# A change to a kernel

A Trainium2 kernel in Tile for eight cores. Each change is traced through the code before it is run; then its result is given, and at the end why.

## The kernel

This version passes the check below.

~~~python
from contextlib import ExitStack
import concourse.bass as bass
from concourse import dve_ops, mybir
F32 = mybir.dt.float32
BF = mybir.dt.bfloat16
HF = mybir.dt.float16
ALU = mybir.AluOpType
ACT = mybir.ActivationFunctionType
AX = mybir.AxisListType
I32 = mybir.dt.int32
ET = mybir.EngineType
GROUPS = [list(range(8))]
NT = 4
CAP = 96
def input_shard_spec():
    c8 = ("core_a", "core_b", "hbm")
    return {
        "x": (c8, None, None),
        "ctx_1024": (c8, None, None),
        "L1_ffn_W1": (c8, None, None),
        "L1_ffn_W2": (c8, None, None),
        "L1_ffn_W3": (c8, None, None),
    }
def kernel(tc, ins, outs):
    nc = tc.nc
    out = outs[0]
    ins = {k: v[:] for k, v in ins.items()}
    V, S, G, PE = nc.vector, nc.scalar, nc.gpsimd, nc.tensor
    pid = nc.vector.partition_id()
    with (
        tc.sbuf_pool(name="const", bufs=1) as cp,
        tc.sbuf_pool(name="work", bufs=2) as wp,
        ExitStack() as late,
    ):
        banks = ExitStack()
        pp = banks.enter_context(tc.psum_pool(name="ps", bufs=2))
        ap_ = banks.enter_context(tc.psum_pool(name="acc", bufs=4))
        def ps(shape=None, dt=F32):
            t = pp.tile([128, 2, 512], F32, name="ps", tag="ps")
            return t
        def acc():
            return ap_.tile([128, 512], F32, name="acc", tag="acc")
        def acc1():
            return ap_.tile([128, 1, 512], F32, name="acc", tag="acc")
        moe0 = ExitStack()
        mp = moe0.enter_context(tc.sbuf_pool(name="moe0", bufs=1, side="right"))
        pre = ExitStack()
        rp = pre.enter_context(tc.sbuf_pool(name="pre", bufs=1, side="right"))
        xb = rp.tile([128, NT, 256], BF, name="xb")
        nc.sync.dma_start(out=xb[:], in_=ins["x"][0].rearrange("(i p) d -> p i d", p=128))
        cb = rp.tile([128, NT, 256], BF, name="cb")
        nc.scalar.dma_start(out=cb[:], in_=ins["ctx_1024"][0].rearrange("(i p) d -> p i d", p=128))
        def load_k(name):
            t = cp.tile([128, 2, 256], BF, name=name)
            nc.sync.dma_start(out=t[:], in_=ins[name].rearrange("(p k) e -> p k e", k=2))
            return t
        def load_n(name, eng):
            t = cp.tile([128, 2, 256], BF, name=name)
            eng.dma_start(out=t[:], in_=ins[name].rearrange("(t p) e -> p t e", p=128))
            return t
        wk0 = load_k("L0_xattn_Wk")
        wq0 = load_k("L0_xattn_Wq")
        wv0 = load_k("L0_xattn_Wv")
        gx = cp.tile([128, 4], F32, name="gx")
        gb = cp.tile([128, 4], BF, name="gb")
        nc.scalar.dma_start(out=gb[:, 0:2], in_=ins["g_xattn"].unsqueeze(0).to_broadcast([128, 2]))
        nc.scalar.dma_start(out=gb[:, 2:4], in_=ins["g_ffn"].unsqueeze(0).to_broadcast([128, 2]))
        rw = cp.tile([64, 256], BF, name="rw")
        nc.sync.dma_start(out=rw[:], in_=ins["L0_ffn_router_weight"])
        ebias = cp.tile([128, 64], BF, name="ebias")
        nc.sync.dma_start(out=ebias[:], in_=ins["L0_ffn_expert_bias"].unsqueeze(0).to_broadcast([128, 64]))
        sw1 = mp.tile([128, 4, 256], BF, name="sw1")
        nc.sync.dma_start(out=sw1[:], in_=ins["L0_ffn_sw1"].rearrange("(t p) d -> p t d", p=128))
        sw2 = mp.tile([128, 2, 512], BF, name="sw2")
        nc.sync.dma_start(out=sw2[:], in_=ins["L0_ffn_sw2"].rearrange("(t p) f -> p t f", p=128))
        wq1 = load_n("L1_xattn_Wq", nc.scalar)
        wk1 = load_n("L1_xattn_Wk", nc.scalar)
        wv1 = load_n("L1_xattn_Wv", nc.scalar)
        wo1 = load_n("L1_xattn_Wo", nc.scalar)
        wg1 = cp.tile([8, 256], BF, name="wg1")
        nc.scalar.dma_start(out=wg1[:], in_=ins["L1_ffn_Wg"])
        bqp = cp.tile([128, 4], BF, name="bqp")
        bkp = cp.tile([128, 4], BF, name="bkp")
        G.memset(bqp[:], 0.0)
        G.memset(bkp[:], 0.0)
        for j in range(4):
            G.memset(bkp[32 * j:32 * j + 1, :], 1.0)
        with nc.allow_non_contiguous_dma("small bias"):
            for j in range(4):
                for t, nm in ((bqp, "L1_xattn_bq"), (bkp, "L1_xattn_bk")):
                    nc.sync.dma_start(
                        out=t[32 * j + 1:32 * j + 17, :],
                        in_=ins[nm].rearrange("(t j m) -> j m t", j=4, m=16)[j],
                    )
        bvb = cp.tile([128, 256], BF, name="bvb")
        nc.sync.dma_start(out=bvb[:], in_=ins["L1_xattn_bv"].unsqueeze(0).to_broadcast([128, 256]))
        w1e = mp.tile([128, 6, 256], BF, name="w1e")
        w3e = mp.tile([128, 6, 256], BF, name="w3e")
        for t, nm in ((w1e, "L1_ffn_W1"), (w3e, "L1_ffn_W3")):
            nc.scalar.dma_start(out=t[:, 0:5, :], in_=ins[nm][0, 0:640, :].rearrange("(t p) d -> p t d", p=128))
            nc.scalar.dma_start(out=t[0:64, 5, :], in_=ins[nm][0, 640:704, :])
        w2e = mp.tile([128, 2, 704], BF, name="w2e")
        nc.scalar.dma_start(out=w2e[:], in_=ins["L1_ffn_W2"][0].rearrange("(t p) h -> p t h", p=128))
        def load_chunk(c):
            s = slice(8 * c, 8 * c + 8)
            w1c = mp.tile([128, 8, 2, 128], BF, name="w1c", tag="w1c", bufs=8)
            w2c = mp.tile([128, 8, 256], BF, name="w2c", tag="w2c", bufs=8)
            nc.sync.dma_start(out=w1c[:], in_=ins["L0_ffn_w1"][s].rearrange("e (p k) f -> p e k f", k=2))
            nc.sync.dma_start(out=w2c[:], in_=ins["L0_ffn_w2"][s].rearrange("e f h -> f e h"))
            return w1c, w2c
        identf = cp.tile([128, 128], F32, name="identf")
        G.memset(identf[:], 1.0)
        G.affine_select(identf[:], identf[:], pattern=[[-1, 128]], compare_op=ALU.is_equal, fill=0.0, base=0, channel_multiplier=1)
        ident = cp.tile([128, 128], BF, name="ident")
        V.tensor_copy(ident[:], identf[:])
        identh = cp.tile([128, 128], HF, name="identh")
        V.tensor_copy(identh[:], identf[:])
        cmask = cp.tile([128, 128], F32, name="cmask")
        G.memset(cmask[:], 0.0)
        G.affine_select(cmask[:], cmask[:], pattern=[[-1, 128]], compare_op=ALU.is_ge, fill=-1e30, base=0, channel_multiplier=1)
        upper = cp.tile([128, 128], BF, name="upper")
        G.memset(upper[:], 1.0)
        G.affine_select(upper[:], upper[:], pattern=[[1, 128]], compare_op=ALU.is_gt, fill=0.0, base=0, channel_multiplier=-1)
        onesb = cp.tile([128, 128], BF, name="onesb")
        G.memset(onesb[:], 1.0)
        before = cp.tile([128, 8, 8], F32, name="before")
        G.memset(before[:], 1.0)
        G.affine_select(before[:], before[:], pattern=[[1, 8], [-1, 8]], compare_op=ALU.is_gt, fill=0.0, base=0, channel_multiplier=0)
        low3 = cp.tile([128, NT, 8], I32, name="low3")
        G.iota(low3[:], pattern=[[0, NT], [-1, 8]], base=7, channel_multiplier=0)
        mhalf = cp.tile([128, NT], F32, name="mhalf")
        G.memset(mhalf[:], -0.5)
        S.activation(gx[:], gb[:], ACT.Tanh)
        def transpose_to(dst, src, m, k=128, dt=BF, eng=None):
            p = ps()
            if dt == BF:
                pv = p[:].bitcast(BF) if hasattr(p[:], "bitcast") else p[:]
                pv = pv.rearrange("p a b -> p (a b)")[0:m, 0:k]
                PE.transpose(pv, src, ident[0:k, 0:k])
            else:
                pv = p[:].rearrange("p a b -> p (a b)")[0:m, 0:k]
                PE.transpose(pv, src, identf[0:k, 0:k])
            (eng or V).tensor_copy(dst, pv) if eng is not S else S.copy(dst, pv)
        def ps_bf(p):
            return p[:].rearrange("p a b -> p (a b)").bitcast(BF)
        ctxT = cp.tile([128, 2, 512], BF, name="ctxT")
        for k in range(2):
            p = acc1()
            pv = ps_bf(p)
            for i in range(NT):
                PE.transpose(pv[:, i * 128:(i + 1) * 128], cb[:, i, k::2], ident[:])
            V.tensor_copy(ctxT[:, k, :], pv[:, 0:512])
        xr = cp.tile([128, NT, 256], F32, name="xr")
        V.tensor_copy(xr[:], xb[:])
        def layernorm():
            xn = wp.tile([128, NT, 256], F32, name="xn", tag="xn", bufs=1)
            mv = wp.tile([128, NT, 2], F32, name="mv", tag="mv")
            rs = wp.tile([128, NT], F32, name="rs", tag="rs")
            st = wp.tile([128, NT, 6], F32, name="st", tag="st")
            for i in range(NT):
                V.bn_stats(st[:, i, :], xr[:, i, :])
                V.bn_aggr(mv[:, i, :], st[:, i, :])
            V.tensor_scalar(rs[:], mv[:, :, 1], 1e-5, None, op0=ALU.add)
            G.tensor_tensor(rs[:], rs[:], mhalf[:], op=ALU.pow)
            for i in range(NT):
                V.tensor_scalar(xn[:, i, :], xr[:, i, :], mv[:, i, 0:1], rs[:, i:i + 1], op0=ALU.subtract, op1=ALU.mult)
            return xn
        def ln_transposed(name, lo=False, pool=cp, rows=None):
            xn = layernorm()
            if rows is not None:
                S.copy(rows[:], xn[:])
            hi = pool.tile([128, 2, 512], HF, name=name)
            low = pool.tile([128, 2, 512], HF, name=name + "l") if lo else None
            for k in range(2):
                p = acc1()
                pf = p[:, 0, :]
                for i in range(NT):
                    PE.transpose(pf[:, i * 128:(i + 1) * 128], xn[:, i, k::2], identf[:])
                S.copy(hi[:, k, :], pf)
                if lo:
                    V.tensor_tensor(low[:, k, :], pf, hi[:, k, :], op=ALU.subtract)
            return hi, low
        kT = rp.tile([128, 2, 512], HF, name="kT0")
        for e in range(2):
            p = acc1()
            for k in range(2):
                PE.matmul(p[:, 0, :], wk0[:, k, e * 128:(e + 1) * 128], ctxT[:, k, :], start=k == 0, stop=k == 1)
            S.copy(kT[:, e, :], p[:, 0, :])
        v0 = rp.tile([128, NT, 256], HF, name="v0")
        for i in range(NT):
            p = acc1()
            for k in range(2):
                PE.matmul(p[:, 0, 0:256], ctxT[:, k, i * 128:(i + 1) * 128], wv0[:, k, :], start=k == 0, stop=k == 1)
            V.tensor_copy(v0[:, i, :], p[:, 0, 0:256])
        xT, _ = ln_transposed("xT0", pool=rp)
        qT = rp.tile([128, 2, 512], HF, name="qT0")
        for e in range(2):
            p = acc1()
            for k in range(2):
                PE.matmul(p[:, 0, :], wq0[:, k, e * 128:(e + 1) * 128], xT[:, k, :], start=k == 0, stop=k == 1)
            S.copy(qT[:, e, :], p[:, 0, :])
        for i in range(NT):
            n = (i + 1) * 128
            p = ps()
            sc = p[:, 0, 0:n]
            for e in range(2):
                PE.matmul(sc, qT[:, e, i * 128:n], kT[:, e, 0:n], start=e == 0, stop=e == 1)
            V.tensor_tensor(p[:, 0, n - 128:n], p[:, 0, n - 128:n], cmask[:], op=ALU.add)
            nm = wp.tile([128, 1], F32, name="nm", tag="nm")
            V.reduce_max(nm[:], sc, axis=AX.X)
            V.tensor_scalar(nm[:], nm[:], -0.0625, None, op0=ALU.mult)
            pr = wp.tile([128, 512], HF, name="pr", tag="pr")
            rsum = wp.tile([128, 1], F32, name="rsum", tag="rsum")
            S.activation(pr[:, 0:n], sc, ACT.Exp, bias=nm[:], scale=0.0625, accum_out=rsum[:])
            pt = acc1()
            ptv = ps_bf(pt).bitcast(HF)
            for j in range(i + 1):
                PE.transpose(ptv[:, j * 128:(j + 1) * 128], pr[:, j * 128:(j + 1) * 128], identh[:])
            pT = wp.tile([128, 512], HF, name="pT", tag="pT")
            V.tensor_copy(pT[:, 0:n], ptv[:, 0:n])
            o = acc()
            for j in range(i + 1):
                PE.matmul(o[:, 0:256], pT[:, j * 128:(j + 1) * 128], v0[:, j, :], start=j == 0, stop=j == i)
            rg = wp.tile([128, 1], F32, name="rg", tag="rg")
            V.reciprocal(rg[:], rsum[:])
            V.tensor_tensor(rg[:], rg[:], gx[:, 0:1], op=ALU.mult)
            V.scalar_tensor_tensor(xr[:, i, :], o[:, 0:256], rg[:], xr[:, i, :], op0=ALU.mult, op1=ALU.add)
        pre.close()
        gp = moe0.enter_context(tc.sbuf_pool(name="gate", bufs=1, side="right", reuse_waits="tile"))
        def transposed_weight(name, src, pad_cols):
            n = 512 if pad_cols else 256
            t = cp.tile([128, 2, n], BF, name=name)
            if pad_cols:
                G.memset(t[:], 0.0)
            for k in range(2):
                p = acc1()
                pv = ps_bf(p)
                for r in range(2):
                    PE.transpose(pv[:, r * 128:(r + 1) * 128], src[:, r, k::2], ident[:])
                if pad_cols:
                    dst = t[:, k, :].rearrange("p (h m) -> p h m", m=32)[:, :, 1:17]
                    V.tensor_copy(dst, pv[:, 0:256].rearrange("p (h m) -> p h m", m=16))
                else:
                    V.tensor_copy(t[:, k, :], pv[:, 0:256])
            return t
        def small_T(name, src, n):
            t = cp.tile([128, 2, n], BF, name=name)
            p = acc1()
            pv = ps_bf(p)
            for k in range(2):
                PE.transpose(pv[:, k * n:(k + 1) * n], src[:, k::2], ident[0:n, 0:n])
            V.tensor_copy(t[:], pv[:, 0:2 * n].rearrange("p (k n) -> p k n", k=2))
            return t
        rwT = small_T("rwT", rw, 64)
        wgT = small_T("wgT", wg1, 8)
        sw1T = mp.tile([128, 2, 512], BF, name="sw1T")
        for k in range(2):
            p = acc1()
            pv = ps_bf(p)
            for t in range(4):
                PE.transpose(pv[:, t * 128:(t + 1) * 128], sw1[:, t, k::2], ident[:])
            V.tensor_copy(sw1T[:, k, :], pv[:, 0:512])
        sw2T = mp.tile([128, 4, 256], BF, name="sw2T")
        for f in range(4):
            p = acc1()
            pv = ps_bf(p)
            for r in range(2):
                PE.transpose(pv[:, r * 128:(r + 1) * 128], sw2[:, r, f * 128:(f + 1) * 128], ident[:])
            V.tensor_copy(sw2T[:, f, :], pv[:, 0:256])
        hT, hTl = ln_transposed("xT1", lo=True, pool=mp)
        cw = mp.tile([128, NT, 64], F32, name="cw")
        sel = cp.tile([128, NT, 64], BF, name="sel")
        for i in range(NT):
            p = acc1()
            lg = p[:, 0, 0:64]
            q = 0
            for a in (hT, hTl):
                for k in range(2):
                    PE.matmul(lg, a[:, k, i * 128:(i + 1) * 128], rwT[:, k, :], start=q == 0, stop=q == 3)
                    q += 1
            sg = wp.tile([128, 64], F32, name="sg", tag="sg")
            S.activation(sg[:], lg, ACT.Sigmoid)
            sb = wp.tile([128, 64], F32, name="sb", tag="sb")
            V.tensor_tensor(sb[:], sg[:], ebias[:], op=ALU.add)
            m8 = wp.tile([128, 8], F32, name="m8", tag="m8")
            V.max(m8[:], sb[:])
            V.tensor_scalar(sel[:, i, :], sb[:], m8[:, 5:6], None, op0=ALU.is_ge)
            tot = wp.tile([128, 1], F32, name="tot", tag="tot")
            V.scalar_tensor_tensor(cw[:, i, :], sb[:], m8[:, 5:6], sg[:], op0=ALU.is_ge, op1=ALU.mult, accum_out=tot[:])
            V.tensor_scalar(tot[:], tot[:], 1e-20, None, op0=ALU.add)
            V.reciprocal(tot[:], tot[:])
            V.tensor_scalar(cw[:, i, :], cw[:, i, :], tot[:], None, op0=ALU.mult)
        cnt = cp.tile([128, 64], F32, name="cnt")
        p = acc1()
        for i in range(NT):
            PE.matmul(p[:, 0, 0:64], onesb[:], sel[:, i, :], start=i == 0, stop=i == NT - 1)
        V.tensor_copy(cnt[:], p[:, 0, 0:64])
        cnts = mp.tile([128, 8, 64], F32, name="cnts")
        with tc.collective(replica_groups=GROUPS, shared_outs=[cnts[:]], sems=1, stream="c") as cc:
            inc = cc.remote_dma_broadcast_einops(cnts[:], cnt[:], remote_sem=cc.sems[0], repeat="R p f -> S p R f")
            cc.wait_inc(cc.sems[0], inc, acquire=[cnts[:]])
        wqT = transposed_weight("wqT", wq1, True)
        wkT = transposed_weight("wkT", wk1, True)
        wvT = transposed_weight("wvT", wv1, False)
        wop = cp.tile([128, 2, 16, 32], BF, name="wop")
        G.memset(wop[:], 0.0)
        V.tensor_copy(wop[:, :, :, 0:16], wo1[:].rearrange("p t (h m) -> p t h m", m=16))
        woT = cp.tile([128, 4, 256], BF, name="woT")
        for t in range(4):
            p = acc1()
            pv = ps_bf(p)
            for r in range(2):
                PE.transpose(pv[:, r * 128:(r + 1) * 128], wop[:, r, 4 * t:4 * t + 4, :].rearrange("p h m -> p (h m)"), ident[:])
            V.tensor_copy(woT[:, t, :], pv[:, 0:256])
        k1T = cp.tile([128, 4, 512], HF, name="k1T")
        for t in range(4):
            p = acc1()
            for k in range(2):
                PE.matmul(p[:, 0, :], wkT[:, k, t * 128:(t + 1) * 128], ctxT[:, k, :], start=k == 0, stop=k == 1)
            V.tensor_scalar(k1T[:, t, :], p[:, 0, :], bkp[:, t:t + 1], None, op0=ALU.add)
        va = cp.tile([128, NT, 16, 32], HF, name="va")
        G.memset(va[:], 0.0)
        for i in range(NT):
            p = acc1()
            for k in range(2):
                PE.matmul(p[:, 0, 0:256], ctxT[:, k, i * 128:(i + 1) * 128], wvT[:, k, :], start=k == 0, stop=k == 1)
            V.tensor_tensor(va[:, i, :, 0:16], p[:, 0, 0:256].rearrange("p (h m) -> p h m", m=16), bvb[:].rearrange("p (h m) -> p h m", m=16), op=ALU.add)
        wpk = cp.tile([128, 4352], BF, name="wpk")
        G.memset(wpk[:, 2816 + 5 * 256:], 0.0)
        for m, src in enumerate((w1e, w3e)):
            for k in range(2):
                p = acc1()
                pv = ps_bf(p)
                for t in range(6):
                    r = 128 if t < 5 else 64
                    PE.transpose(pv[:, t * 128:t * 128 + r], src[0:r, t, k::2], ident[0:r, 0:r])
                S.copy(wpk[:, m * 1408 + k * 704:m * 1408 + (k + 1) * 704], pv[:, 0:704])
        for t in range(6):
            h0, r0 = (t * 128, 0) if t < 5 else (576, 64)
            p = acc1()
            pv = ps_bf(p)
            for dt_ in range(2):
                PE.transpose(pv[:, dt_ * 128:(dt_ + 1) * 128], w2e[:, dt_, h0:h0 + 128], ident[:])
            S.copy(wpk[r0:, 2816 + t * 256:2816 + (t + 1) * 256], pv[r0:, 0:256])
        bef = cp.tile([128, 8, 1], F32, name="bef")
        V.tensor_copy(bef[:], before[:, bass.ds(pid, 1), :].rearrange("p a r -> p r a"))
        prod = mp.tile([128, 8, 64], F32, name="prod")
        V.tensor_tensor(prod[:], cnts[:], bef[:].to_broadcast([128, 8, 64]), op=ALU.mult)
        room = cp.tile([128, 64], F32, name="room")
        V.tensor_reduce(room[:], prod[:].rearrange("p r e -> p e r"), axis=AX.X, op=ALU.add)
        V.tensor_scalar(room[:], room[:], -1.0, float(CAP), op0=ALU.mult, op1=ALU.add)
        cwT = mp.tile([64, 512], HF, name="cwT")
        pT_ = ps()
        for i in range(NT):
            p = acc1()
            for j in range(i + 1):
                PE.matmul(p[:, 0, 0:64], upper[:] if j == i else onesb[:], sel[:, j, :], start=j == 0, stop=j == i)
            ok = wp.tile([128, 64], F32, name="ok", tag="ok")
            V.tensor_tensor(ok[:], p[:, 0, 0:64], room[:], op=ALU.is_lt)
            V.tensor_tensor(cw[:, i, :], cw[:, i, :], ok[:], op=ALU.mult)
            PE.transpose(pT_[0:64, 0, i * 128:(i + 1) * 128], cw[:, i, :], identf[:])
        V.tensor_copy(cwT[:], pT_[0:64, 0, :])
        cwd = nc.dram_tensor("cwd", [64, 512], HF, kind="Internal")[:]
        nc.sync.dma_start(out=cwd[:, :], in_=cwT[:])
        accs = [acc() for _ in range(NT)]
        hs = mp.tile([128, 4, 512], HF, name="hs")
        for f2 in range(2):
            p = ps()
            for a in range(2):
                f = 2 * f2 + a
                for k in range(2):
                    PE.matmul(p[:, a, :], sw1T[:, k, f * 128:(f + 1) * 128], hT[:, k, :], start=k == 0, stop=k == 1)
            S.activation(hs[:, 2 * f2:2 * f2 + 2, :], p[:], ACT.Gelu_apprx_tanh)
        for i in range(NT):
            for f in range(4):
                PE.matmul(accs[i][:, 0:256], hs[:, f, i * 128:(i + 1) * 128], sw2T[:, f, :], start=f == 0, stop=False)
        for e2 in range(32):
            if e2 % 4 == 0:
                w1c, w2c = load_chunk(e2 // 4)
                gt = gp.tile([128, 8, 512], HF, name="gt", tag="gt", bufs=2)
                nc.sync.dma_start(out=gt[:], in_=cwd[8 * (e2 // 4):8 * (e2 // 4) + 8, :].unsqueeze(0).to_broadcast([128, 8, 512]))
            p = ps()
            for a in range(2):
                for k in range(2):
                    PE.matmul(p[:, a, :], w1c[:, 2 * (e2 % 4) + a, k, :], hT[:, k, :], start=k == 0, stop=k == 1)
            hm = wp.tile([128, 2, 512], HF, name="hm", tag="hm")
            S.activation(hm[:], p[:], ACT.Gelu_apprx_tanh)
            hg = wp.tile([128, 2, 512], HF, name="hg", tag="hg")
            V.tensor_tensor(hg[:], hm[:], gt[:, 2 * (e2 % 4):2 * (e2 % 4) + 2, :], op=ALU.mult)
            for a in range(2):
                for i in range(NT):
                    PE.matmul(accs[i][:, 0:256], hg[:, a, i * 128:(i + 1) * 128], w2c[:, 2 * (e2 % 4) + a, :], start=False, stop=e2 == 31 and a == 1)
        for i in range(NT):
            V.scalar_tensor_tensor(xr[:, i, :], accs[i][:, 0:256], gx[:, 2:3], xr[:, i, :], op0=ALU.mult, op1=ALU.add)
        moe0.close()
        wl = late.enter_context(tc.sbuf_pool(name="wall", bufs=1, side="right", reuse_waits="tile"))
        wall = wl.tile([128, 8, 4352], BF, name="wall")
        with tc.collective(replica_groups=GROUPS, shared_outs=[wall[:]], sems=1, stream="w") as cc:
            inc = cc.remote_dma_broadcast_einops(wall[:], wpk[:], remote_sem=cc.sems[0], repeat="R p f -> S p R f")
            cc.wait_inc(cc.sems[0], inc, acquire=[wall[:]])
        attn = ExitStack()
        lp = attn.enter_context(tc.sbuf_pool(name="attn", bufs=1, side="right", reuse_waits="tile"))
        def keep_warm(n, pool_bank):
            wm = wp.tile([128, 512], BF, name="wm", tag="wm", bufs=1)
            S.copy(wm[:], xr[:, 0:2, :].rearrange("p a d -> p (a d)"))
            w = pool_bank()
            for _ in range(n):
                PE.matmul(w[:], onesb[:], wm[:], start=True, stop=True)
        keep_warm(16, acc)
        aT, _ = ln_transposed("xT2", pool=lp)
        q1T = lp.tile([128, 4, 512], HF, name="q1T")
        for t in range(4):
            p = ps()
            for k in range(2):
                PE.matmul(p[:, 0, :], wqT[:, k, t * 128:(t + 1) * 128], aT[:, k, :], start=k == 0, stop=k == 1)
            V.tensor_scalar(q1T[:, t, :], p[:, 0, :], bqp[:, t:t + 1], 0.25, op0=ALU.add, op1=ALU.mult)
        oT = lp.tile([128, 4, 512], HF, name="oT")
        lim = lp.tile([128, 4, 2], F32, name="lim")
        def attention():
            def scores(t, kt, a):
                p = ps()
                for b in range(2):
                    j = 2 * a + b
                    PE.matmul(p[:, b, :], k1T[32 * j:32 * j + 32, t, kt * 128:(kt + 1) * 128], q1T[32 * j:32 * j + 32, t, :], start=True, stop=True, tile_position=(32 * j, 0))
                return p
            def weigh(O, L, t, kt, e, a):
                for j in (2 * a, 2 * a + 1):
                    PE.matmul(O[32 * j:32 * j + 32, :], va[:, kt, 4 * t + j, :], e[:, j, :], start=kt == 0, stop=kt == NT - 1, tile_position=(0, 32 * j))
                for j in (2 * a, 2 * a + 1):
                    PE.matmul(L[32 * j:32 * j + 32, :], onesb[:, 0:32], e[:, j, :], start=kt == 0, stop=kt == NT - 1, tile_position=(0, 32 * j))
            def finish(O, L, t):
                V.tensor_reduce(lim[:, t, 0:1], L[:], axis=AX.X, op=ALU.min)
                V.tensor_reduce(lim[:, t, 1:2], L[:], axis=AX.X, op=ALU.max)
                rl = lp.tile([128, 512], F32, name="rl", tag="rl", bufs=2)
                for hf in range(2):
                    cs = slice(256 * hf, 256 * hf + 256)
                    V.reciprocal(rl[:, cs], L[:, cs])
                    V.tensor_tensor(oT[:, t, cs], O[:, cs], rl[:, cs], op=ALU.mult)
            with tc.manual_schedule(engines={ET.PE, ET.Activation}):
                last = None
                for t in range(4):
                    O = acc()
                    L = acc()
                    for kt in range(NT):
                        e = lp.tile([128, 4, 512], BF, name="pe", tag="pe", bufs=3)
                        for a in range(2):
                            p = scores(t, kt, a)
                            S.activation(e[:, 2 * a:2 * a + 2, :], p[:], ACT.Exp)
                            if last is not None:
                                weigh(*last, a)
                                if a == 1 and kt == 0:
                                    finish(*last[0:3])
                        last = (O, L, t, kt, e)
                for a in range(2):
                    weigh(*last, a)
                finish(*last[0:3])
        attention()
        okv = lp.tile([128, 4, 2], F32, name="okv")
        V.tensor_scalar(okv[:, :, 0], lim[:, :, 0], 1e-25, None, op0=ALU.is_ge)
        V.tensor_scalar(okv[:, :, 1], lim[:, :, 1], 1e30, None, op0=ALU.is_le)
        oks = lp.tile([128, 1], F32, name="oks")
        V.tensor_reduce(oks[:], okv[:].rearrange("p a b -> p (a b)"), axis=AX.X, op=ALU.add)
        okb = lp.tile([128, 1], BF, name="okb")
        V.tensor_copy(okb[:], oks[:])
        p = acc1()
        PE.matmul(p[0:1, 0, 0:1], okb[:], onesb[:, 0:1], start=True, stop=True)
        oki = lp.tile([1, 1], mybir.dt.int32, name="oki")
        V.tensor_copy(oki[:], p[0:1, 0, 0:1])
        okr = nc.values_load(oki[0:1, 0:1], min_val=0, max_val=1024)
        with tc.If(okr < 1024):
            for t in range(4):
                for i in range(NT):
                    nmx = lp.tile([128, 4, 32], F32, name="nmx", tag="nmx", bufs=2)
                    V.memset(nmx[:], 0.0)
                    for a in range(2):
                        p = ps()
                        for b in range(2):
                            j = 2 * a + b
                            PE.matmul(p[:, b, :], q1T[32 * j:32 * j + 32, t, i * 128:(i + 1) * 128], k1T[32 * j:32 * j + 32, t, :], start=True, stop=True, tile_position=(32 * j, 0))
                        V.tensor_reduce(nmx[:, 2 * a:2 * a + 2, 0], p[:], axis=AX.X, op=ALU.max)
                    V.tensor_scalar(nmx[:, :, 0], nmx[:, :, 0], -1.0, None, op0=ALU.mult)
                    p = acc1()
                    PE.transpose(p[:, 0, 0:128], nmx[:].rearrange("p a b -> p (a b)"), identf[:])
                    V.tensor_tensor(q1T[:, t, i * 128:(i + 1) * 128], q1T[:, t, i * 128:(i + 1) * 128], p[:, 0, 0:128], op=ALU.add)
            attention()
        for i in range(NT):
            o = acc()
            for t in range(4):
                PE.matmul(o[:, 0:256], oT[:, t, i * 128:(i + 1) * 128], woT[:, t, :], start=t == 0, stop=t == 3)
            V.scalar_tensor_tensor(xr[:, i, :], o[:, 0:256], gx[:, 1:2], xr[:, i, :], op0=ALU.mult, op1=ALU.add)
        attn.close()
        banks.close()
        pf = late.enter_context(tc.psum_pool(name="pf", bufs=6))
        def bank():
            return pf.tile([128, 512], F32, name="bank", tag="bank")
        def acc1():
            return pf.tile([128, 1, 512], F32, name="bank", tag="bank")
        lp = late.enter_context(tc.sbuf_pool(name="late", bufs=1, side="right", reuse_waits="tile"))
        slot_id = lp.tile([128, 1024], HF, name="slot_id")
        G.iota(slot_id[:], pattern=[[1, 1024]], base=0, channel_multiplier=0, allow_small_or_imprecise_dtypes=True)
        xgT = lp.tile([128, 2, 1536], BF, name="xgT")
        G.memset(xgT[:, :, 1024:], 0.0)
        yT = lp.tile([128, 2, 1536], BF, name="yT")
        xn3 = lp.tile([128, NT, 256], HF, name="xn3")
        fT, fTl = ln_transposed("xT3", lo=True, pool=lp, rows=xn3)
        lgs = lp.tile([128, NT, 8], F32, name="lgs")
        p = acc1()
        for i in range(NT):
            q = 0
            for a in (fT, fTl):
                for k in range(2):
                    PE.matmul(p[:, 0, 8 * i:8 * i + 8], a[:, k, i * 128:(i + 1) * 128], wgT[:, k, :], start=q == 0, stop=q == 3)
                    q += 1
        V.tensor_copy(lgs[:], p[:, 0, 0:32].rearrange("p (i e) -> p i e", e=8))
        key = lp.tile([128, NT, 8], I32, name="key")
        V.tensor_scalar(key[:], lgs[:].bitcast(I32), -8, None, op0=ALU.bitwise_and)
        V.tensor_tensor(key[:], key[:], low3[:], op=ALU.bitwise_or)
        keyf = key[:].bitcast(F32)
        top = lp.tile([128, NT, 8], F32, name="top")
        for i in range(NT):
            V.max(top[:, i, :], keyf[:, i, :])
        sel1 = lp.tile([128, NT, 8], F32, name="sel1")
        V.tensor_tensor(sel1[:], keyf, top[:, :, 1:2].to_broadcast([128, NT, 8]), op=ALU.is_ge)
        selb = lp.tile([128, 2, NT, 8], BF, name="selb")
        V.tensor_copy(selb[:, 0], sel1[:])
        pre1 = lp.tile([128, NT, 8], F32, name="pre1")
        V.memset(pre1[:], 0.0)
        for e in range(1, 8):
            V.tensor_tensor(pre1[:, :, e:e + 1], pre1[:, :, e - 1:e], sel1[:, :, e - 1:e], op=ALU.add)
        V.tensor_copy(selb[:, 1], pre1[:])
        pc = acc1()
        for g in range(2):
            for i in range(NT):
                PE.matmul(pc[:, 0, 8 * g:8 * g + 8], onesb[:], selb[:, g, i, :], start=i == 0, stop=i == NT - 1)
        cnti = lp.tile([128, 16], I32, name="cnti")
        V.tensor_scalar(cnti[:, 0:8], pc[:, 0, 0:8], 1.0, None, op0=ALU.max)
        V.tensor_copy(cnti[:, 8:16], pc[:, 0, 8:16])
        pl = acc1()
        for i in range(NT):
            o = pl[:, 0, 8 * i:8 * i + 8]
            for j in range(NT):
                PE.matmul(o, onesb[:], selb[:, 1, j, :], start=j == 0, stop=False)
            for j in range(i + 1):
                PE.matmul(o, upper[:] if j == i else onesb[:], selb[:, 0, j, :], start=False, stop=j == i)
        place = lp.tile([128, NT, 8], F32, name="place")
        V.scalar_tensor_tensor(place[:], pl[:, 0, 0:32].rearrange("p (i e) -> p i e", e=8), 1.0, sel1[:], op0=ALU.add, op1=ALU.mult)
        sa = lp.tile([128, NT], F32, name="sa")
        sb_ = lp.tile([128, NT], F32, name="sb_")
        V.tensor_reduce(sa[:], place[:], axis=AX.X, op=ALU.max)
        V.tensor_reduce(sb_[:], place[:], axis=AX.X, op=ALU.add)
        isa_ = lp.tile([128, NT, 8], F32, name="isa")
        V.tensor_tensor(isa_[:], place[:], sa[:].unsqueeze(2).to_broadcast([128, NT, 8]), op=ALU.is_equal)
        V.tensor_tensor(sb_[:], sb_[:], sa[:], op=ALU.subtract)
        V.tensor_scalar(sb_[:], sb_[:], -1.0, None, op0=ALU.add)
        V.tensor_scalar(sa[:], sa[:], -1.0, None, op0=ALU.add)
        ex = lp.tile([128, NT, 8], F32, name="ex")
        big = lp.tile([128, NT], F32, name="big")
        V.tensor_reduce(big[:], lgs[:], axis=AX.X, op=ALU.max)
        V.tensor_tensor(ex[:], lgs[:], big[:].unsqueeze(2).to_broadcast([128, NT, 8]), op=ALU.subtract)
        S.activation(ex[:], ex[:], ACT.Exp)
        sm = lp.tile([128, NT], F32, name="sm")
        V.tensor_reduce(sm[:], ex[:], axis=AX.X, op=ALU.add)
        V.reciprocal(sm[:], sm[:])
        V.tensor_tensor(ex[:], ex[:], sm[:].unsqueeze(2).to_broadcast([128, NT, 8]), op=ALU.mult)
        V.tensor_tensor(ex[:], ex[:], sel1[:], op=ALU.mult)
        tot = lp.tile([128, NT], F32, name="tot1")
        V.tensor_reduce(tot[:], ex[:], axis=AX.X, op=ALU.add)
        V.tensor_tensor(isa_[:], isa_[:], ex[:], op=ALU.mult)
        wa = lp.tile([128, NT], F32, name="wa")
        wb = lp.tile([128, NT], F32, name="wb")
        V.tensor_reduce(wa[:], isa_[:], axis=AX.X, op=ALU.add)
        V.tensor_tensor(wb[:], tot[:], wa[:], op=ALU.subtract)
        V.tensor_scalar(tot[:], tot[:], 1e-20, None, op0=ALU.add)
        V.reciprocal(tot[:], tot[:])
        V.tensor_scalar(tot[:], tot[:], gx[:, 3:4], None, op0=ALU.mult)
        V.tensor_tensor(wa[:], wa[:], tot[:], op=ALU.mult)
        V.tensor_tensor(wb[:], wb[:], tot[:], op=ALU.mult)
        ohw = lp.tile([128, NT, 1024], HF, name="ohw")
        oh = lp.tile([128, NT, 1024], HF, name="oh")
        for i in range(NT):
            oa = lp.tile([128, 1024], HF, name="oa", tag="oa", bufs=2)
            ob = wp.tile([128, 2, 512], HF, name="ob", tag="hm")[:].rearrange("p a b -> p (a b)")
            V.tensor_scalar(oa[:], slot_id[:], sa[:, i:i + 1], None, op0=ALU.is_equal)
            V.tensor_scalar(ob, slot_id[:], sb_[:, i:i + 1], None, op0=ALU.is_equal)
            V.tensor_tensor(oh[:, i, :], oa[:], ob, op=ALU.add)
        for h in range(2):
            for k in range(2):
                p = bank()
                for i in range(NT):
                    PE.matmul(p[:], xn3[:, i, k::2], oh[:, i, h * 512:(h + 1) * 512], start=i == 0, stop=i == NT - 1)
                (S.copy if k else V.tensor_copy)(xgT[:, k, h * 512:(h + 1) * 512], p[:])
        def reg(col, engines, hi):
            return nc.values_load(
                cnti[0:1, col:col + 1], engines=engines, min_val=0, max_val=hi,
                skip_runtime_bounds_check_because="counts of 512 tokens, two experts each",
            )
        hgs_ = [lp.tile([128, 6, 512], BF, name=f"hgs{b}") for b in range(2)]
        s1_ = [lp.tile([128, 512], BF, name=f"s1{b}") for b in range(3)]
        xe_ = [lp.tile([128, 2, 512], BF, name=f"xe{b}") for b in range(2)]
        ye_ = [wp.tile([128, 2, 512], BF, name=f"ye{b}", tag="hg") for b in range(2)]
        back = lp.tile([128, 8, 512], HF, name="back")
        for b in range(2):
            G.memset(ye_[b][:], 0.0)
        def fetch(e):
            n = reg(e, [ET.PE, ET.Activation], 512)
            nv, off = reg(e, [ET.DVE], 512), reg(8 + e, [ET.DVE], 1024)
            sh = [g.shape_register(e % 3) for g in (PE, S, V)]
            V.move_shape([sh[2]], [[(1, nv)]])
            V.tensor_copy(xe_[e % 2][:], xgT[:, :, bass.ds(off, 512)])
            PE.move_shape([sh[0]], [[(1, n)]])
            S.move_shape([sh[1]], [[(1, n)]])
            return sh, off
        def up(e, t, sh):
            rp, ra, rv = sh
            h0 = t * 128 if t < 5 else 576
            pm = [bank(), bank()]
            for m in range(2):
                for k in range(2):
                    c0 = m * 1408 + k * 704 + h0
                    PE.matmul(pm[m][:].shape_from_register(rp), wall[:, e, c0:c0 + 128], xe_[e % 2][:, k, :].shape_from_register(rp), start=k == 0, stop=k == 1)
            s1 = s1_[t % 3]
            S.activation(s1[:].shape_from_register(ra), pm[0][:].shape_from_register(ra), ACT.Silu)
            V.custom_op(
                dve_ops.TENSOR_MUL_SAT, out=hgs_[e % 2][:, t, :].shape_from_register(rv), in0=s1[:].shape_from_register(rv),
                in1=pm[1][:].shape_from_register(rv), s0=3.3e38, s1=-3.3e38,
            )
        def down(e, t, sh, y):
            for d in range(2):
                c0 = 2816 + t * 256 + d * 128
                PE.matmul(y[d][:].shape_from_register(sh[0]), wall[:, e, c0:c0 + 128], hgs_[e % 2][:, t, :].shape_from_register(sh[0]), start=t == 0, stop=t == 5)
        def store(e, sh, off, y):
            for d in range(2):
                S.activation(ye_[e % 2][:, d, :].shape_from_register(sh[1]), y[d][:].shape_from_register(sh[1]), ACT.Copy)
            V.tensor_copy(yT[:, :, bass.ds(off, 512)], ye_[e % 2][:])
        oab = {}
        def gated_one_hot(i, step):
            if step == 0:
                oab[0] = lp.tile([128, 1024], HF, name="oa", tag="oa", bufs=2)
                V.tensor_scalar(oab[0][:], slot_id[:], sa[:, i:i + 1], wa[:, i:i + 1], op0=ALU.is_equal, op1=ALU.mult)
            elif step == 1:
                oab[1] = wp.tile([128, 2, 512], HF, name="ob", tag="hm")[:].rearrange("p a b -> p (a b)")
                V.tensor_scalar(oab[1], slot_id[:], sb_[:, i:i + 1], wb[:, i:i + 1], op0=ALU.is_equal, op1=ALU.mult)
            else:
                V.tensor_tensor(ohw[:, i, :], oab[0][:], oab[1], op=ALU.add)
        def back_tile(s_):
            p = pf.tile([128, 1, 512], F32, name="yb", tag="yb", bufs=2)
            pv = ps_bf(p).bitcast(HF)
            for i in range(NT):
                PE.transpose(pv[:, i * 128:(i + 1) * 128], ohw[:, i, s_ * 128:(s_ + 1) * 128], identh[:])
            S.copy(back[:, s_, :], pv[:, 0:512])
        with tc.manual_schedule(engines={ET.PE, ET.Activation, ET.DVE}):
            prev = None
            cur = fetch(0)
            for e in range(9):
                nxt = None
                y = [pf.tile([128, 512], F32, name="yb", tag="yb", bufs=2) for _ in range(2)] if e else None
                for t in range(6):
                    if e < 8:
                        up(e, t, cur[0])
                    if t == 1 and e < 7:
                        nxt = fetch(e + 1)
                    if e:
                        down(e - 1, t, prev[0], y)
                    if 2 <= t and e < 4 and t < 5:
                        gated_one_hot(e, t - 2)
                if e:
                    store(e - 1, *prev, y)
                if 4 <= e < 8:
                    back_tile(2 * (e - 4))
                    back_tile(2 * (e - 4) + 1)
                prev, cur = cur, nxt
        accs1 = [bank() for _ in range(NT)]
        for s_ in range(8):
            p = acc1()
            pv = ps_bf(p)
            for d in range(2):
                PE.transpose(pv[:, d * 128:(d + 1) * 128], yT[:, d, s_ * 128:(s_ + 1) * 128], ident[:])
            yr = lp.tile([128, 256], BF, name="yr", tag="yr", bufs=4)
            if s_ % 2:
                S.copy(yr[:], pv[:, 0:256])
            else:
                V.tensor_copy(yr[:], pv[:, 0:256])
            for i in range(NT):
                PE.matmul(accs1[i][:, 0:256], back[:, s_, i * 128:(i + 1) * 128], yr[:], start=s_ == 0, stop=s_ == 7)
        xo = lp.tile([128, NT, 256], BF, name="xo")
        every = [wall[:, :, i * 256:(i + 1) * 256] for i in range(NT)]
        with tc.collective(replica_groups=GROUPS, shared_outs=every, sems=NT, stream="o") as cc:
            incs = []
            for i in range(NT):
                V.tensor_tensor(xo[:, i, :], accs1[i][:, 0:256], xr[:, i, :], op=ALU.add)
                incs.append(cc.remote_dma_broadcast_einops(every[i], xo[:, i, :], remote_sem=cc.sems[i], repeat="R p f -> S p R f"))
            for i in range(NT):
                cc.wait_inc(cc.sems[i], incs[i], acquire=[every[i]])
        for i in range(NT):
            (nc.sync if i % 2 else nc.scalar).dma_start(out=out[:, i * 128:(i + 1) * 128, :].rearrange("r p d -> p r d"), in_=every[i])
~~~

## The check

Each version is built for the chip and then run in the instruction-level simulator with its race detector on. The run must end, and the outputs must be finite and agree with the reference within bounds. A version can fail by a data race, a semaphore race, a deadlock, NaN or inf, wrong values, a read of memory that it has not written, or a refusal by the build. The simulator fills memory that was never written with NaN and refuses most reads of bytes that still belong to an earlier tile. Tile gives a tile its slot at its first write; tiles of one tag take their slots in the order in which the code first writes them, while other ready work may be reordered; a deadlock over slots is found when the kernel is built.

## Change 1, to the kernel above

~~~diff
--- before.py
+++ after.py
@@ -26,7 +26,6 @@
     out = outs[0]
     ins = {k: v[:] for k, v in ins.items()}
     V, S, G, PE = nc.vector, nc.scalar, nc.gpsimd, nc.tensor
-    pid = nc.vector.partition_id()
     with (
         tc.sbuf_pool(name="const", bufs=1) as cp,
         tc.sbuf_pool(name="work", bufs=2) as wp,
@@ -128,6 +127,16 @@
         G.affine_select(before[:], before[:], pattern=[[1, 8], [-1, 8]], compare_op=ALU.is_gt, fill=0.0, base=0, channel_multiplier=0)
         low3 = cp.tile([128, NT, 8], I32, name="low3")
         G.iota(low3[:], pattern=[[0, NT], [-1, 8]], base=7, channel_multiplier=0)
+        column = cp.tile([64, 512], HF, name="column")
+        G.iota(column[:], pattern=[[1, 512]], base=1, channel_multiplier=0, allow_small_or_imprecise_dtypes=True)
+        zeros = cp.tile([128, 128], BF, name="zeros")
+        G.memset(zeros[:], 0.0)
+        hm_ = [mp.tile([128, 512], HF, name=f"hm{b}") for b in range(3)]
+        hg_ = [mp.tile([128, 512], BF, name=f"hg{b}") for b in range(3)]
+        for b in range(3):
+            G.memset(hm_[b][:], 0.0)
+        pk = mp.tile([128, 8, 260], HF, name="pk")
+        G.memset(pk[:, :, 128:], 0.0)
         mhalf = cp.tile([128, NT], F32, name="mhalf")
         G.memset(mhalf[:], -0.5)
         S.activation(gx[:], gb[:], ACT.Tanh)
@@ -290,15 +299,37 @@
             V.tensor_scalar(tot[:], tot[:], 1e-20, None, op0=ALU.add)
             V.reciprocal(tot[:], tot[:])
             V.tensor_scalar(cw[:, i, :], cw[:, i, :], tot[:], None, op0=ALU.mult)
-        cnt = cp.tile([128, 64], F32, name="cnt")
-        p = acc1()
-        for i in range(NT):
-            PE.matmul(p[:, 0, 0:64], onesb[:], sel[:, i, :], start=i == 0, stop=i == NT - 1)
-        V.tensor_copy(cnt[:], p[:, 0, 0:64])
-        cnts = mp.tile([128, 8, 64], F32, name="cnts")
-        with tc.collective(replica_groups=GROUPS, shared_outs=[cnts[:]], sems=1, stream="c") as cc:
-            inc = cc.remote_dma_broadcast_einops(cnts[:], cnt[:], remote_sem=cc.sems[0], repeat="R p f -> S p R f")
-            cc.wait_inc(cc.sems[0], inc, acquire=[cnts[:]])
+        for k in range(2):
+            (S.copy if k else V.tensor_copy)(pk[:, :, k * 64:(k + 1) * 64], hT[:, k, :].rearrange("p (c j) -> p c j", j=64))
+        pg = acc1()
+        for i in range(NT):
+            PE.transpose(pg[0:64, 0, i * 128:(i + 1) * 128], cw[:, i, :], identf[:])
+        S.copy(pk[0:64, :, 128:192], pg[0:64, 0, :].rearrange("p (c j) -> p c j", j=64))
+        pr_ = acc1()
+        for i in range(NT):
+            for j in range(i + 1):
+                PE.matmul(pr_[0:64, 0, i * 128:(i + 1) * 128], sel[:, j, :], upper[:] if j == i else onesb[:], start=j == 0, stop=j == i)
+        V.tensor_copy(pk[0:64, :, 192:256], pr_[0:64, 0, :].rearrange("p (c j) -> p c j", j=64))
+        pn = acc1()
+        for i in range(NT):
+            PE.matmul(pn[0:64, 0, 0:8], sel[:, i, :], onesb[:, 0:8], start=i == 0, stop=i == NT - 1)
+        V.tensor_copy(pk[0:64, :, 256], pn[0:64, 0, 0:8])
+        rx = mp.tile([128, 8, 260], HF, name="rx")
+        with tc.collective(replica_groups=GROUPS, shared_outs=[rx[:]], sems=1, stream="c") as cc:
+            inc = cc.remote_dma_broadcast_einops(rx[:], pk[:], remote_sem=cc.sems[0], rearrange="R P S F -> S P R F")
+            cc.wait_inc(cc.sems[0], inc, acquire=[rx[:]])
+        SH = [acc() for _ in range(2)]
+        hs = mp.tile([128, 4, 512], HF, name="hs")
+        for f2 in range(2):
+            p = ps()
+            for a in range(2):
+                f = 2 * f2 + a
+                for k in range(2):
+                    PE.matmul(p[:, a, :], sw1T[:, k, f * 128:(f + 1) * 128], hT[:, k, :], start=k == 0, stop=k == 1)
+            S.activation(hs[:, 2 * f2:2 * f2 + 2, :], p[:], ACT.Gelu_apprx_tanh)
+        for i in range(NT):
+            for f in range(4):
+                PE.matmul(SH[i // 2][:, (i % 2) * 256:(i % 2) * 256 + 256], hs[:, f, i * 128:(i + 1) * 128], sw2T[:, f, :], start=f == 0, stop=False)
         wqT = transposed_weight("wqT", wq1, True)
         wkT = transposed_weight("wkT", wk1, True)
         wvT = transposed_weight("wvT", wv1, False)
@@ -342,56 +373,79 @@
             for dt_ in range(2):
                 PE.transpose(pv[:, dt_ * 128:(dt_ + 1) * 128], w2e[:, dt_, h0:h0 + 128], ident[:])
             S.copy(wpk[r0:, 2816 + t * 256:2816 + (t + 1) * 256], pv[r0:, 0:256])
-        bef = cp.tile([128, 8, 1], F32, name="bef")
-        V.tensor_copy(bef[:], before[:, bass.ds(pid, 1), :].rearrange("p a r -> p r a"))
-        prod = mp.tile([128, 8, 64], F32, name="prod")
-        V.tensor_tensor(prod[:], cnts[:], bef[:].to_broadcast([128, 8, 64]), op=ALU.mult)
-        room = cp.tile([128, 64], F32, name="room")
-        V.tensor_reduce(room[:], prod[:].rearrange("p r e -> p e r"), axis=AX.X, op=ALU.add)
+        hx = mp.tile([128, 2, 512], BF, name="hx")
+        room = mp.tile([64, 8], F32, name="room")
+        prod = mp.tile([64, 8, 8], F32, name="prod")
+        V.tensor_tensor(prod[:], before[0:64], rx[0:64, :, 256].unsqueeze(1).to_broadcast([64, 8, 8]), op=ALU.mult)
+        V.tensor_reduce(room[:], prod[:], axis=AX.X, op=ALU.add)
         V.tensor_scalar(room[:], room[:], -1.0, float(CAP), op0=ALU.mult, op1=ALU.add)
-        cwT = mp.tile([64, 512], HF, name="cwT")
-        pT_ = ps()
-        for i in range(NT):
-            p = acc1()
-            for j in range(i + 1):
-                PE.matmul(p[:, 0, 0:64], upper[:] if j == i else onesb[:], sel[:, j, :], start=j == 0, stop=j == i)
-            ok = wp.tile([128, 64], F32, name="ok", tag="ok")
-            V.tensor_tensor(ok[:], p[:, 0, 0:64], room[:], op=ALU.is_lt)
-            V.tensor_tensor(cw[:, i, :], cw[:, i, :], ok[:], op=ALU.mult)
-            PE.transpose(pT_[0:64, 0, i * 128:(i + 1) * 128], cw[:, i, :], identf[:])
-        V.tensor_copy(cwT[:], pT_[0:64, 0, :])
+        okx = mp.tile([64, 8, 64], HF, name="okx")
+        cwm = mp.tile([64, 512], HF, name="cwm")
+        V.tensor_tensor(okx[:], rx[0:64, :, 192:256], room[:].unsqueeze(2).to_broadcast([64, 8, 64]), op=ALU.is_lt)
+        V.tensor_tensor(cwm[:].rearrange("p (b j) -> p b j", j=64), rx[0:64, :, 128:192], okx[:], op=ALU.mult)
         cwd = nc.dram_tensor("cwd", [64, 512], HF, kind="Internal")[:]
-        nc.sync.dma_start(out=cwd[:, :], in_=cwT[:])
-        accs = [acc() for _ in range(NT)]
-        hs = mp.tile([128, 4, 512], HF, name="hs")
-        for f2 in range(2):
-            p = ps()
-            for a in range(2):
-                f = 2 * f2 + a
+        nc.sync.dma_start(out=cwd[:, :], in_=cwm[:])
+        for k in range(2):
+            S.copy(hx[:, k, :].rearrange("p (b j) -> p b j", j=64), rx[:, :, k * 64:(k + 1) * 64])
+        reach = mp.tile([64, 512], HF, name="reach")
+        V.scalar_tensor_tensor(reach[:], cwm[:], 0.0, column[:], op0=ALU.is_gt, op1=ALU.mult)
+        nl = mp.tile([64, 1], F32, name="nl")
+        V.tensor_reduce(nl[:], reach[:], axis=AX.X, op=ALU.max)
+        nlh = mp.tile([64, 1], HF, name="nlh")
+        V.tensor_scalar(nlh[:], nl[:], 1.0, None, op0=ALU.max)
+        pl0 = ps()
+        PE.matmul(pl0[0:1, 0, 0:64], nlh[:], identh[0:64, 0:64], start=True, stop=True)
+        cnti0 = mp.tile([1, 64], I32, name="cnti0")
+        V.tensor_copy(cnti0[:], pl0[0:1, 0, 0:64])
+        yd = [acc() for _ in range(2)]
+        chunks = {}
+        with tc.manual_schedule(engines={ET.PE, ET.Activation, ET.DVE}):
+            for d in range(2):
+                PE.matmul(yd[d][:], zeros[:], hx[:, 0, :], start=True, stop=False)
+            def up0(e):
+                if e % 8 == 0:
+                    gt = gp.tile([128, 8, 512], HF, name="gt", tag="gt", bufs=3)
+                    nc.sync.dma_start(out=gt[:], in_=cwd[e:e + 8, :].unsqueeze(0).to_broadcast([128, 8, 512]))
+                    chunks[e // 8] = (*load_chunk(e // 8), gt)
+                if e % 4 == 0:
+                    _, chunks["n"] = nc.values_load_multi_w_load_instructions(
+                        cnti0[0:1, e:e + 4], engines=[ET.PE, ET.Activation], min_val=0, max_val=512,
+                        skip_runtime_bounds_check_because="last of 512 columns, at least 1",
+                    )
+                n = chunks["n"][e % 4]
+                w1c, w2c, gt = chunks[e // 8]
+                rp, ra = PE.shape_register(e % 3), S.shape_register(e % 3)
+                PE.move_shape([rp], [[(1, n)]])
+                S.move_shape([ra], [[(1, n)]])
+                p = pp.tile([128, 512], F32, name="up", tag="up", bufs=4)
                 for k in range(2):
-                    PE.matmul(p[:, a, :], sw1T[:, k, f * 128:(f + 1) * 128], hT[:, k, :], start=k == 0, stop=k == 1)
-            S.activation(hs[:, 2 * f2:2 * f2 + 2, :], p[:], ACT.Gelu_apprx_tanh)
-        for i in range(NT):
-            for f in range(4):
-                PE.matmul(accs[i][:, 0:256], hs[:, f, i * 128:(i + 1) * 128], sw2T[:, f, :], start=f == 0, stop=False)
-        for e2 in range(32):
-            if e2 % 4 == 0:
-                w1c, w2c = load_chunk(e2 // 4)
-                gt = gp.tile([128, 8, 512], HF, name="gt", tag="gt", bufs=2)
-                nc.sync.dma_start(out=gt[:], in_=cwd[8 * (e2 // 4):8 * (e2 // 4) + 8, :].unsqueeze(0).to_broadcast([128, 8, 512]))
-            p = ps()
-            for a in range(2):
-                for k in range(2):
-                    PE.matmul(p[:, a, :], w1c[:, 2 * (e2 % 4) + a, k, :], hT[:, k, :], start=k == 0, stop=k == 1)
-            hm = wp.tile([128, 2, 512], HF, name="hm", tag="hm")
-            S.activation(hm[:], p[:], ACT.Gelu_apprx_tanh)
-            hg = wp.tile([128, 2, 512], HF, name="hg", tag="hg")
-            V.tensor_tensor(hg[:], hm[:], gt[:, 2 * (e2 % 4):2 * (e2 % 4) + 2, :], op=ALU.mult)
-            for a in range(2):
-                for i in range(NT):
-                    PE.matmul(accs[i][:, 0:256], hg[:, a, i * 128:(i + 1) * 128], w2c[:, 2 * (e2 % 4) + a, :], start=False, stop=e2 == 31 and a == 1)
-        for i in range(NT):
-            V.scalar_tensor_tensor(xr[:, i, :], accs[i][:, 0:256], gx[:, 2:3], xr[:, i, :], op0=ALU.mult, op1=ALU.add)
+                    PE.matmul(p[:].shape_from_register(rp), w1c[:, e % 8, k, :], hx[:, k, :].shape_from_register(rp), start=k == 0, stop=k == 1)
+                S.activation(hm_[e % 3][:].shape_from_register(ra), p[:].shape_from_register(ra), ACT.Gelu_apprx_tanh)
+                V.tensor_tensor(hg_[e % 3][:], hm_[e % 3][:], gt[:, e % 8, :], op=ALU.mult)
+            def down0(e):
+                w2c = chunks[e // 8][1]
+                rp = PE.shape_register(e % 3)
+                for d in range(2):
+                    PE.matmul(yd[d][:].shape_from_register(rp), w2c[:, e % 8, d * 128:(d + 1) * 128], hg_[e % 3][:].shape_from_register(rp), start=False, stop=False)
+            for e in range(66):
+                if e < 64:
+                    up0(e)
+                if e >= 2:
+                    down0(e - 2)
+            for d in range(2):
+                PE.matmul(yd[d][:], zeros[:], hx[:, 0, :], start=False, stop=True)
+        yo = mp.tile([128, 8, 2, 64], HF, name="yo")
+        ry = mp.tile([128, 8, 128], HF, name="ry")
+        for d in range(2):
+            (S.copy if d else V.tensor_copy)(yo[:, :, d, :], yd[d][:].rearrange("p (b j) -> p b j", j=64))
+        with tc.collective(replica_groups=GROUPS, shared_outs=[ry[:]], sems=1, stream="y") as cc:
+            inc = cc.remote_dma_broadcast_einops(ry[:], yo[:].rearrange("p b d j -> p b (d j)"), remote_sem=cc.sems[0], rearrange="R P S F -> S P R F")
+            cc.wait_inc(cc.sems[0], inc, acquire=[ry[:]])
+        for i in range(NT):
+            o = SH[i // 2][:, (i % 2) * 256:(i % 2) * 256 + 256]
+            for d in range(2):
+                PE.matmul(o[:, d * 128:(d + 1) * 128], ry[:, 2 * i:2 * i + 2, d * 64:(d + 1) * 64], identh[:], start=False, stop=True)
+            V.scalar_tensor_tensor(xr[:, i, :], o, gx[:, 2:3], xr[:, i, :], op0=ALU.mult, op1=ALU.add)
         moe0.close()
         wl = late.enter_context(tc.sbuf_pool(name="wall", bufs=1, side="right", reuse_waits="tile"))
         wall = wl.tile([128, 8, 4352], BF, name="wall")
~~~

### Trace

1. Hunks in diff order.
 - `pid` is dropped.
 - New constants: `column` [64,512] HF and `zeros` [128,128] BF in `cp`; `hm_` x3, `hg_` x3 and `pk` [128,8,260] HF in `mp`.
 - The count broadcast on stream "c" becomes an exchange of `pk` into `rx` on one semaphore.
 - The shared expert moves up and accumulates in `SH`, two `acc` tiles that each hold two 256-column token tiles.
 - The capacity step is rebuilt on 64 partitions (`room`, `prod`, `okx`, `cwm`, `reach`, `nl`, `nlh`), with its counts in `cnti0` on one.
 - The expert loop becomes `up0`/`down0` with shape registers, a new PSUM tag "up" with `bufs=4` in `pp`, `yd` (two `acc` tiles), and `gt` with bufs=3.
 - A return exchange on stream "y" (`yo` to `ry`) adds into `SH` by identity matmuls.

2. Constants. `pk[:, :, 128:]` is zeroed on all partitions. Columns 0:128 are written from `hT` on 128 partitions. On partitions 0:64, columns 128:192, 192:256 and 256 are overwritten. Columns 257:260 and the upper partitions keep zeros. Every byte sent has a writer, so no NaN leaves here.

3. Exchange "c". Chunk S of `pk` goes to rank S, and `rx[:, r]` holds what source r sent; `cc.wait_inc(cc.sems[0], inc, acquire=[rx[:]])` precedes the reads. `before[p,a,b]` is 1 for a > b. `prod[p,b,r] = before[p,b,r] * rx[p,r,256]` summed over r gives the selections on lower ranks, the same quantity as the old `bef` product. The largest rank or count from one core is 512, exact in fp16.

4. Routing rows. `sel[:, j, :]` as stationary gives 64 output partitions and `upper` as moving gives 128 token columns: the transposed form of the old prefix count. Each 128-column group in `pr_` completes before the next `start` clears the bank's bits, and nothing is added to a finished group later. This is sound.

5. SBUF totals.
 - `mp`: passing tiles kept 91904 bytes per partition, new tiles about 24.3 KB (`hm_` 3072, `hg_` 3072, `pk` and `rx` 4160 each, `hx` 2048, `yo` and `ry` 2048 each, the rest small), so about 116.2 KB.
 - `gt`: 3 x 8192 = 24576. `cp`: 45760. `wp`: 19072. The MoE phase is about 205600 bytes against about 208 KiB.
 - Late phase: `wall` 69632, `late` pool 74144, `cp` 45760, `wp` 19072, in all 208608. Both fit, the second by about 4,200 bytes.

6. PSUM totals. Does the new tag fit?
 - `pp` has `bufs=2` and `ps` tiles `[128, 2, 512]` F32: 4096 bytes a partition, two banks, so tag "ps" takes 2 x 2 = 4 banks.
 - `ap_` has `bufs=4` with one-bank tiles: tag "acc" takes 4 banks. The passing kernel therefore fills all 8.
 - `p = pp.tile([128, 512], F32, name="up", tag="up", bufs=4)` is a different tag with its own four slots of 2 KiB: 4 further banks.
 - The sum is 4 + 4 + 4 = 12 banks, 24 KiB a partition. The Trainium skill's page on PSUM gives 8 banks of 2 KiB, 16 KiB a partition.

7. Could "up" reuse the "ps" banks? Slots are shared by tiles of the same tag, and these tags differ. `ps` is not retired: it is used before the loop (`pl0 = ps()`, the shared expert) and again in `scores` in the attention. Both tags belong to the one pool `pp`, which stays open until `banks.close()`. That close, followed by a fresh `pf` pool with "bank" 6 + "yb" 2 = 8 banks, is how this kernel divides PSUM anew elsewhere; no such close surrounds the expert loop. The three tags coexist and need 12 of 8 banks. The build has no space for them.

8. `acc` slots, in case the space question were absent. `SH` holds two from the shared expert until the final add. The weight transposes rotate through the other two. `yd` then takes those two, and no further `acc` tile is requested before `yd` is drained into `yo`. The first `acc` after that comes later still. No slot cycle appears.

9. Accumulation in `SH`. For i=0, f=0..3 writes columns 0:256 of `SH[0]`, with `start=f == 0`. For i=1, f=0 also has `start` true, in the same bank and quadrants, columns 256:512. The Trainium skill's PSUM page states that such a matmul clears the bits of the whole 2 KiB bank in the written quadrants, not only its columns. After it, columns 0:256 hold data with clear bits. Later, for i=0, `PE.matmul(o[:, d * 128:(d + 1) * 128], ry[...], identh[:], start=False, stop=True)` finds clear bits and overwrites. The shared-expert term of token tile 0 is lost, and likewise tile 2 in `SH[1]`. Tiles 1 and 3 keep theirs. By that page this is a wrong-value fault.

10. Expert loop. `yd[d]` is started once over all 512 columns with `zeros`, so later narrower matmuls add correctly. At e=0, `n` comes from `cnti0[0:1, 0:4]`; at e=30 from `28:32`; at e=63 from `60:64`; all written before. `hm_` is memset, so columns beyond n are finite, and `gt` is zero there because `nl`, the maximum of `reach`, is the last nonzero column. `hg_` is written full width. The register index e % 3 and the `hm_`/`hg_` index agree; `down0(e-2)` runs after `up0(e)`, and register e%3 is rewritten at `up0(e+3)`, after `down0(e)` in program order. No fault here.

11. Return exchange. `yo` is [128, 8, 2, 64] and fully written. `ry[:, 2i:2i+2, d*64:...]` is a 128-column stationary operand against `identh`, both fp16, giving tokens by d. Feature order 128d + p matches `w2c[..., d*128:...]` and `sw2T`. Waits are present.

12. Ranking. The space fault of step 6 is met while the kernel is built, before any instruction runs. The lost shared-expert term of step 9 would come next, as wrong values, if the banks were found. The forecast is a refusal by the build for lack of PSUM space, with wrong values as the less likely first failure.

Verdict before the run: the build refuses it (chance of passing: 3 in 100).

### Result

The version was refused by the build.

~~~text
AssertionError: matmul: the stationary operand (lhsT) lowers to [[1024, 128], [128, 2], [1, 64]], which must be a [K, M] pattern with exactly one free dimension (got 3 dims including the partition dim); slice or rearrange lhsT so its free dims merge (the compiler back end: "RHS AP can only have one free dimension")
~~~

## Trying a fix

The message names a stationary operand lowered to [[1024, 128], [128, 2], [1, 64]]. `ry` is [128, 8, 128], so its row is 1024; `ry[:, 2 * i:2 * i + 2, d * 64:(d + 1) * 64]` takes two blocks 128 apart, 64 elements each, and they cannot merge. The change's return matmul set it off, and step 11 took it for a plain 128-column operand. A repair can supply 128 adjacent token columns; one copy per d after the exchange keeps the sends and the full-width matmul. No other printed stationary operand has two free dimensions. The refusal came before placement, so steps 6 and 9 still stand: "up" raises PSUM to 12 banks, and the second `start` in each `SH` bank loses a term. Both are mended too.

~~~diff
--- before.py
+++ after.py
@@ -328,7 +328,9 @@
                     PE.matmul(p[:, a, :], sw1T[:, k, f * 128:(f + 1) * 128], hT[:, k, :], start=k == 0, stop=k == 1)
             S.activation(hs[:, 2 * f2:2 * f2 + 2, :], p[:], ACT.Gelu_apprx_tanh)
+        for h in range(2):
+            PE.matmul(SH[h][:], zeros[:], hT[:, 0, :], start=True, stop=False)
         for i in range(NT):
             for f in range(4):
-                PE.matmul(SH[i // 2][:, (i % 2) * 256:(i % 2) * 256 + 256], hs[:, f, i * 128:(i + 1) * 128], sw2T[:, f, :], start=f == 0, stop=False)
+                PE.matmul(SH[i // 2][:, (i % 2) * 256:(i % 2) * 256 + 256], hs[:, f, i * 128:(i + 1) * 128], sw2T[:, f, :], start=False, stop=False)
         wqT = transposed_weight("wqT", wq1, True)
         wkT = transposed_weight("wkT", wk1, True)
@@ -418,8 +420,10 @@
                 PE.move_shape([rp], [[(1, n)]])
                 S.move_shape([ra], [[(1, n)]])
-                p = pp.tile([128, 512], F32, name="up", tag="up", bufs=4)
+                if e % 2 == 0:
+                    chunks["p"] = ps()
+                p = chunks["p"][:, e % 2, :]
                 for k in range(2):
-                    PE.matmul(p[:].shape_from_register(rp), w1c[:, e % 8, k, :], hx[:, k, :].shape_from_register(rp), start=k == 0, stop=k == 1)
-                S.activation(hm_[e % 3][:].shape_from_register(ra), p[:].shape_from_register(ra), ACT.Gelu_apprx_tanh)
+                    PE.matmul(p.shape_from_register(rp), w1c[:, e % 8, k, :], hx[:, k, :].shape_from_register(rp), start=k == 0, stop=k == 1)
+                S.activation(hm_[e % 3][:].shape_from_register(ra), p.shape_from_register(ra), ACT.Gelu_apprx_tanh)
                 V.tensor_tensor(hg_[e % 3][:], hm_[e % 3][:], gt[:, e % 8, :], op=ALU.mult)
             def down0(e):
@@ -442,8 +446,11 @@
             inc = cc.remote_dma_broadcast_einops(ry[:], yo[:].rearrange("p b d j -> p b (d j)"), remote_sem=cc.sems[0], rearrange="R P S F -> S P R F")
             cc.wait_inc(cc.sems[0], inc, acquire=[ry[:]])
+        rz = mp.tile([128, 2, 512], HF, name="rz")
+        for d in range(2):
+            V.tensor_copy(rz[:, d, :].rearrange("p (b j) -> p b j", j=64), ry[:, :, d * 64:(d + 1) * 64])
         for i in range(NT):
             o = SH[i // 2][:, (i % 2) * 256:(i % 2) * 256 + 256]
             for d in range(2):
-                PE.matmul(o[:, d * 128:(d + 1) * 128], ry[:, 2 * i:2 * i + 2, d * 64:(d + 1) * 64], identh[:], start=False, stop=True)
+                PE.matmul(o[:, d * 128:(d + 1) * 128], rz[:, d, i * 128:(i + 1) * 128], identh[:], start=False, stop=True)
             V.scalar_tensor_tensor(xr[:, i, :], o, gx[:, 2:3], xr[:, i, :], op0=ALU.mult, op1=ALU.add)
         moe0.close()
~~~

Each slice of `rz` is one run of 128 columns, so the refused operand is gone. `rz` adds 2048 bytes, about 207650 of about 212,800. The expert tiles take the halves of `ps` tiles, which keeps PSUM at 4 + 4 banks, and the zero matmul sets every bit of both `SH` banks before anything is added. The remaining risk is a fault in the register shapes, the four-value loads or the slots of "acc", none of which has run yet. A pass is somewhat likelier than not. Chance of passing: 62 in 100.

The patched version stopped with an error in the simulator.

~~~text
concourse.bass_interp.WorkerFailure: Worker process crashed during simulation: 2 (exit code 1), 3 (exit code 1), 4 (exit code 1), 5 (exit code 1), 6 (exit code 1), 7 (exit code 1), 8 (exit code 1)
Worker 2 raised RuntimeError: I-1791: start=False matmul into acc_563 outside an open accumulation group in that PSUM bank (none started, already stopped, or the data belongs to another group): missing start=True?
(The other workers' errors are in this exception's `raised`, and on stderr.)
~~~

### A second try, on top of the first

The build now accepts the kernel: the operand and the PSUM space of the first try are cured, and a fault they hid shows. A `start=False` matmul into `acc_563` found no open group in its bank. The message does not print the line, so the bank is likely one of `SH`. Each has one group over 512 columns, opened by the zero matmul, yet four return matmuls write its quarters and each carries `stop=True`. The first, `i=0`, `d=0`, closes it; `d=1` then comes with `start=False` after the stop. The change wrote that flag, and the first try left it, so that patch fell short. `yd` stops once, full width. The repair must keep the group open through all four quarters and stop it once; reads follow. The same loop serves both banks.

~~~diff
--- before.py
+++ after.py
@@ -449,9 +449,13 @@
         for d in range(2):
             V.tensor_copy(rz[:, d, :].rearrange("p (b j) -> p b j", j=64), ry[:, :, d * 64:(d + 1) * 64])
-        for i in range(NT):
-            o = SH[i // 2][:, (i % 2) * 256:(i % 2) * 256 + 256]
-            for d in range(2):
-                PE.matmul(o[:, d * 128:(d + 1) * 128], rz[:, d, i * 128:(i + 1) * 128], identh[:], start=False, stop=True)
-            V.scalar_tensor_tensor(xr[:, i, :], o, gx[:, 2:3], xr[:, i, :], op0=ALU.mult, op1=ALU.add)
+        for h in range(2):
+            for i in (2 * h, 2 * h + 1):
+                o = SH[h][:, (i % 2) * 256:(i % 2) * 256 + 256]
+                for d in range(2):
+                    PE.matmul(o[:, d * 128:(d + 1) * 128], rz[:, d, i * 128:(i + 1) * 128], identh[:], start=False, stop=False)
+            PE.matmul(SH[h][:], zeros[:], rz[:, 0, :], start=False, stop=True)
+            for i in (2 * h, 2 * h + 1):
+                o = SH[h][:, (i % 2) * 256:(i % 2) * 256 + 256]
+                V.scalar_tensor_tensor(xr[:, i, :], o, gx[:, 2:3], xr[:, i, :], op0=ALU.mult, op1=ALU.add)
         moe0.close()
         wl = late.enter_context(tc.sbuf_pool(name="wall", bufs=1, side="right", reuse_waits="tile"))
~~~

Each `SH` bank now has one `start`, over all 512 columns, and one `stop`, over the same 512. The closing matmul adds zero and overlaps every quarter, so it follows them, and both reads follow it. `zeros` times finite `rz` adds nothing, and no tile is new, so the space totals stay. If the message instead meant `yd` and its register widths, it returns unchanged. The attention and the last layer have not yet been seen to run behind this loop. Chance of passing: 77 in 100.

The patched version passed the check.

The last patch changes only the matmuls into `SH` and the order of their reads, so the pass shows that the message meant a bank of `SH`; the patched version was not run on a chip. The whole patch cures the refusal; moving the `stop` serves the check's group rule. It gives up the four separate "up" tiles, adds a copy into `rz`, and the first token tile's read now waits for the whole bank. Laying out `yo` before the send could replace that copy.

## Why change 1 failed

The rule comes from the message: the stationary operand of a matmul must have exactly one free dimension. Two free dims merge only if the outer step equals the inner count times the inner step. Here the inner run is 64 × 1 = 64, while `ry` keeps the other half `d` between two token blocks. Before the change no stationary operand ran across the blocks of two cores: those taken from the exchanged `wall` are column slices of one block, `wall[:, e, c0:c0 + 128]`, and the stationary operands of the expert layer were plain column slices such as `hg[:, a, i * 128:(i + 1) * 128]`.

The second rule is the simulator's: for matmuls written as they are here, a `start=False` matmul needs an open accumulation group in its bank and quadrants, and a `stop=True` on part of the columns there ends that group. The earlier `accs` tiles held one token tile each, with only the last expert's matmul stopping it. The Trainium skill's page on PSUM gives `last_mm` no observable effect on trn2, so moving the `stop` alone cures a fault for the check. A second `start` in one bank and quadrant is different: it clears bits that a later add needs.

On a chip. The build refuses this version, so no program exists and nothing reaches a chip.

The trace in hindsight. The forecast of a refusal was right, but by a wrong cause: steps 6, 7 and 12 blame PSUM space, and the message names the stationary operand.

Step 11 handled the deciding line and closed it: "is a 128-column stationary operand". The count of 128 is right, but it is 2 × 64 in two free dims of steps 128 and 1.

Step 12, "The space fault of step 6 is met while the kernel is built", is false as the first fault; the matmul assertion came first. The sum of 4 + 4 + 4 = 12 banks against 8 recounts, but no run met a refusal for it. The patched version lacks tag "up" and takes a `ps()` pair every second expert.

Step 9's lost tiles 0 and 2 follow from the PSUM page and were not run. The patched version starts each `SH` bank once with `zeros`. Step 9 quotes `stop=True` on the return matmuls but does not ask what the stop does to the `start=False` matmul that follows in the same bank; the first try's run stopped on a group fault, and the run with one stop per bank passed. Step 12's "would come next, as wrong values" is therefore false for the check too: with space found and the operand mended, the simulator's group rule would stop the run before any output is compared.

To carry over. When a change feeds a slice of a tile with several free dimensions to a matmul as its stationary operand, write out the steps and counts and check that the free dims merge into one, besides counting the columns. When several results share one PSUM bank and the same quadrants, and one is still added to after another has started, let only the first matmul there carry `start`; for the check, let only the last carry `stop`. Results that are each finished before the next one starts, as in step 4, may each have their own.
